# A change to a kernel

A Trainium2 kernel in Tile for eight cores. Each change is traced through the code before it is run; then its result is given, and at the end why.

## The inputs

From the reference program:

~~~python
kernel_name = 'mk_decoder_preln_d1_seqx_r4_095a4c'
~~~

The reference program's inputs, by name, type and shape, before any split over the cores:

~~~text
x: bfloat16 [4, 1024, 256]
ctx_1024: bfloat16 [4, 77, 256]
L0_attn_qkv_w: bfloat16 [768, 256]
L0_attn_qkv_b: bfloat16 [768]
L0_attn_out_w: bfloat16 [256, 256]
L0_attn_out_b: bfloat16 [256]
L0_xattn_Wq: bfloat16 [256, 256]
L0_xattn_bq: bfloat16 [256]
L0_xattn_Wk: bfloat16 [256, 256]
L0_xattn_bk: bfloat16 [256]
L0_xattn_Wv: bfloat16 [256, 256]
L0_xattn_bv: bfloat16 [256]
L0_xattn_Wo: bfloat16 [256, 256]
L0_xattn_bo: bfloat16 [256]
L0_ffn_W_router: bfloat16 [256, 8]
L0_ffn_b_router: bfloat16 [8]
L0_ffn_W1: bfloat16 [8, 256, 1024]
L0_ffn_b1: bfloat16 [8, 1024]
L0_ffn_W2: bfloat16 [8, 1024, 256]
L0_ffn_b2: bfloat16 [8, 256]
~~~

## The kernel

This version passes the check below. Lines that stand in the diff are not repeated here, as marked.

~~~python
import ml_dtypes
import numpy as np
import concourse.bass as bass
from concourse import mybir
from concourse.kernels.custom_comms.mesh import tile_mesh_allgather_device
from contextlib import ExitStack
BF = mybir.dt.bfloat16
F32 = mybir.dt.float32
AF = mybir.ActivationFunctionType
OP = mybir.AluOpType
AX = mybir.AxisListType
D, H, DH = 256, 16, 16
S, SQ, CTX = 1024, 512, 77
NE, FF = 8, 1024
I32 = mybir.dt.int32
PSUM = bass.MemoryType.PSUM
CHUNKS = ((0, 256), (256, 256))
def input_shard_spec():
    return {
        "x": (("core_a", "core_b"), None, None),
        "ctx_1024": (("core_a", "core_b"), None, None),
    }
def _tables():
    il = np.arange(128)
    q = np.zeros((128, SQ))
    kown = np.zeros((128, SQ))
    koth = np.zeros((2, 128, SQ))
    for j in range(4):
        for qb in range(4):
            sl = slice(128 * qb, 128 * qb + 128)
            q[32 * j + 16 + qb, sl] = 1
            q[32 * j + 20 + qb, sl] = 1
            q[32 * j + 24 + qb, sl] = il
            for lb in range(4):
                kl = slice(128 * lb, 128 * lb + 128)
                for tab, dist in ((kown, lb - qb), (koth[0], lb + 4 - qb), (koth[1], lb - 4 - qb)):
                    s = np.sign(dist)
                    tab[32 * j + 16 + qb, kl] = -4 * 128 * abs(dist)
                    tab[32 * j + 20 + qb, kl] = -4 * s * il
                    tab[32 * j + 24 + qb, kl] = 4 * s
        kown[32 * j + 28 : 32 * j + 30] = 1
        koth[:, 32 * j + 28 : 32 * j + 30] = 1
    slope = np.zeros((128, 4))
    for t in range(4):
        for j in range(4):
            slope[32 * j + 16 : 32 * j + 28, t] = 0.5 ** (4 * t + j)
            slope[32 * j + 28 : 32 * j + 32, t] = 1
    dist = np.abs(il[:, None] - il[None, :]).astype(np.float32)
    selb = np.zeros((128, 4))
    for j in range(4):
        selb[32 * j + 16, j] = 1
    return q, kown, koth, slope, dist, selb
def kernel(tc, ins, outs):
    nc = tc.nc
    ins = {k: v[:] for k, v in ins.items()}
    out = outs[0][:].rearrange("b s d -> (b s) d")
    bf = lambda a: np.ascontiguousarray(a).astype(ml_dtypes.bfloat16)
    tq, tko, tkx, tslope, tdist, tselb = _tables()
    c_id = nc.inline_tensor(bf(np.eye(128)), name="c_id")
    c_q = nc.inline_tensor(bf(tq), name="c_q")
    c_ko = nc.inline_tensor(bf(tko), name="c_ko")
    c_kx = nc.inline_tensor(bf(tkx), name="c_kx")
    c_sl = nc.inline_tensor(tslope.astype(np.float32), name="c_sl")
    c_selb = nc.inline_tensor(bf(tselb), name="c_selb")
    def nosync(a, b):
        tc.add_manual_dep(a.ins, b.ins.name, mybir.DependencyInfo(mybir.DependencyClass.NoSync, mybir.DependencyReason.DATA), reason="order")
    def sync(a, b):
        tc.add_manual_dep(a.ins, b.ins.name, mybir.DependencyInfo(mybir.DependencyClass.Sync, mybir.DependencyReason.DATA), reason="order")
    with ExitStack() as es:
        cst = es.enter_context(tc.tile_pool(name="cst", bufs=1))
        wk = es.enter_context(tc.tile_pool(name="wk", bufs=2))
# ... lines 72 to 77 stand in the diff
            return ps2.tile(shape, dt, name=name, tag="sp")
        def pt(shape, dt, name):
            return ps1.tile(shape, dt, name=name, tag="ps1")
        def ac(shape, dt, name):
            return ps1.tile(shape, dt, name=name, tag="acc")
        flip = [0]
        def mix(shape, dt, name):
            flip[0] ^= 1
            return (pt if flip[0] else ac)(shape, dt, name)
        def order(insts):
            for a, b in zip(insts, insts[1:]):
                nosync(b, a)
            return insts[-1]
        xt = C([128, 8, D], BF, "xt")
        wqkv = C([128, 6, D], BF, "wqkv")
        ident = C([128, 128], BF, "ident")
        qtab = C([128, SQ], BF, "qtab")
        ktab = C([128, 2, SQ], BF, "ktab")
        slope = C([128, 4], F32, "slope")
        x = ins["x"]
        half = nc.sync.snap(nc.sync.partition_id() % 2)
        last_sp = order([
            nc.sync.dma_start(xt[:, 0:4, :], x[0, bass.ds(half * 512, 512), :].rearrange("(t p) d -> p t d", p=128)),
            nc.sync.dma_start(xt[:, 4:8, :], x[0, bass.ds((1 - half) * 512, 512), :].rearrange("(t p) d -> p t d", p=128)),
            nc.sync.dma_start(ktab[:, 1, :], c_kx[bass.ds(half, 1)].rearrange("o p s -> p (o s)")),
        ])
        order([
            nc.scalar.dma_start(ident[:], c_id[:]),
            nc.scalar.dma_start(wqkv[:], ins["L0_attn_qkv_w"].rearrange("(i p) d -> p i d", p=128)),
            nc.scalar.dma_start(qtab[:], c_q[:]),
            nc.scalar.dma_start(ktab[:, 0, :], c_ko[:]),
        ])
        rq = C([128, 128], BF, "rq")
        nc.vector.memset(rq[0:32, :], 0.0)
        qb = ins["L0_attn_qkv_b"].rearrange("(t j w e) -> t j w e", t=4, j=4, w=3)
        disti = C([128, 128], I32, "disti")
        dist = C([128, 128], F32, "dist")
        last_pool = order([
            nc.gpsimd.iota(disti[:], [[1, 128]], base=0, channel_multiplier=-1),
            nc.gpsimd.dma_start(rq[0:4, :].rearrange("t (j e) -> t j e", j=4)[:, :, 0:16], qb[:, :, 0, :]),
            nc.gpsimd.dma_start(slope[:], c_sl[:]),
            nc.gpsimd.dma_start(rq[4:8, :].rearrange("t (j e) -> t j e", j=4)[:, :, 0:16], qb[:, :, 2, :]),
        ])
        di = nc.vector.scalar_tensor_tensor(dist[:], disti[:], -1.0, disti[:], OP.mult, OP.max)
        wqT = C([128, 2, H, 32], BF, "wqT")
        wkT = C([128, 2, H, 32], BF, "wkT")
        wvT = C([128, 2, H, DH], BF, "wvT")
        vaug = C([128, 8, H, 32], BF, "vaug")
        nc.gpsimd.memset(wqT[:, :, :, 16:32], 0.0)
        nc.gpsimd.memset(wkT[:, :, :, 16:32], 0.0)
        nc.gpsimd.memset(vaug[:, :, :, 16:32], 1.0)
        mhalf = C([128, 4], F32, "mhalf")
        nc.vector.memset(mhalf[:], -0.5)
        def rsqrt(mv, n, tag):
            y = wk.tile([128, n], F32, name=tag + "y", tag="rs_y")
# ... lines 133 to 139 stand in the diff
                a = nc.vector.bn_stats(st[:, i, :], src(i))
                if after is not None:
                    nosync(a, after)
            for i in range(n):
                nc.vector.bn_aggr(mv[:, i, :], st[:, i, :])
            rs = rsqrt(mv, n, name)
            if "s" in norm:
                nb = wk.tile([128, n], F32, name=name + "_nb", tag="ln_nb")
                nc.vector.scalar_tensor_tensor(nb[:], mv[:, :, 0], -1.0, rs[:], OP.mult, OP.mult)
            xn = wk.tile([128, n, D], BF, name=name + "_xn", tag="ln_xn")
            last = None
            for j, e in enumerate(evac):
                p = ps([128, 2, 256], BF, name + "_T")
                for k in range(2):
                    i = 2 * j + k
                    if norm[i] == "v":
                        last = nc.vector.tensor_scalar(xn[:, i, :], src(i), mv[:, i, 0:1], rs[:, i : i + 1], OP.subtract, OP.mult)
# ... lines 157 to 173 stand in the diff
        ex = C([128, H, 128], BF, "ex")
        def ex_heads(t):
            for h in range(4 * t, 4 * t + 4):
                nc.scalar.activation(ex[:, h, :], dist[:], AF.Exp, scale=-(0.5**h))
        ex_heads(0)
# ... lines 179 to 185 stand in the diff
            nc.scalar.copy(wvT[:, c], pv[:, :, 2, :])
# ... lines 187 to 193 stand in the diff
        kT = C([128, 4, 2, 512], BF, "kT")
        xnT = C([128, 2, S], BF, "xnT")
# ... lines 196 to 221 stand in the diff
        outb1 = C([1, D], BF, "outb1")
        brb = C([128, NE], BF, "brb")
        bo1 = C([1, D], BF, "bo1")
        woutr = C([128, 2, D], BF, "woutr")
        xw = {n: C([128, 2, D], BF, "x" + n) for n in ("Wq", "Wk", "Wv", "Wo")}
        ctxr = C([CTX, D], BF, "ctxr")
        wrt = C([128, 2, NE], BF, "wrt")
        b2t = C([NE, D], BF, "b2t")
        ones1 = C([1, 128], BF, "ones1")
        nc.gpsimd.memset(ones1[:], 1.0)
        w1 = C([128, NE, 2, FF], BF, "w1")
        w2 = C([128, NE, 8, D], BF, "w2")
        cols_in = [(rows[64 + 2 * i : 66 + 2 * i, :], ins["L0_xattn_" + n].rearrange("(c f) -> c f", f=128)) for i, n in enumerate(("bq", "bk", "bv"))]
        order([last_sp] + [nc.sync.dma_start(d, s) for d, s in [
            (woutr[:], ins["L0_attn_out_w"].rearrange("(c p) d -> p c d", p=128)),
            (xw["Wo"][:], ins["L0_xattn_Wo"].rearrange("(c p) d -> p c d", p=128)),
            (ctxr[:], ins["ctx_1024"][0]),
            (xw["Wk"][:], ins["L0_xattn_Wk"].rearrange("(c p) d -> p c d", p=128)),
            (xw["Wq"][:], ins["L0_xattn_Wq"].rearrange("(c p) d -> p c d", p=128)),
            (xw["Wv"][:], ins["L0_xattn_Wv"].rearrange("(c p) d -> p c d", p=128)),
            (bo1[:], ins["L0_xattn_bo"].partition_broadcast(1)),
            (outb1[:], ins["L0_attn_out_b"].partition_broadcast(1)),
            (rows[0:64, :], ins["L0_ffn_b1"].rearrange("e (c f) -> (e c) f", f=128)),
        ] + cols_in])
        def late_loads(after):
            ld = [
                (selb[:], c_selb[:]),
                (brb[:], ins["L0_ffn_b_router"].partition_broadcast(128)),
                (wrt[:], ins["L0_ffn_W_router"].rearrange("(c p) e -> p c e", p=128)),
                (b2t[:], ins["L0_ffn_b2"]),
            ]
            for e in range(NE):
                ld.append((w1[:, e], ins["L0_ffn_W1"][e].rearrange("(c p) f -> p c f", p=128)))
                ld.append((w2[:, e], ins["L0_ffn_W2"][e].rearrange("(c p) d -> p c d", p=128)))
            prev = None
            for d, s in ld:
                a = nc.sync.dma_start(d, s)
                sync(a, after)
                if prev is not None:
                    nosync(a, prev)
                prev = a
        woT = C([128, 4, 2, 128], BF, "woT")
        xWoT = C([128, 2, D], BF, "xWoT")
        gT = C([128, 2, CTX], BF, "gT")
        kbr = C([1, CTX], BF, "kbr")
        vo = C([CTX, D], BF, "vo")
        outr = C([1, D], BF, "outr")
        cols = C([128, 72], F32, "cols")
        colsb = C([128, 72], BF, "colsb")
        b1c = lambda e, f: cols[:, e * 8 + f : e * 8 + f + 1]
        bqc = lambda c: colsb[:, 64 + c : 65 + c]
        bkc = lambda c: colsb[:, 66 + c : 67 + c]
        bvc = lambda c: colsb[:, 68 + c : 69 + c]
        def late_weights(pt, cp):
            wop = C([128, 2, 4, 4, 32], BF, "wop")
            nc.gpsimd.memset(wop[:], 0.0)
            for c in range(2):
                nc.gpsimd.tensor_copy(wop[:, c, :, :, 0:16], woutr[:, c, :].rearrange("p (t j e) -> p t j e", t=4, j=4))
# ... lines 280 to 308 stand in the diff
            nT = C([128, 2, D], BF, "nT")
            uvec = C([128, 2], BF, "uvec")
            wvec = C([128, 2], F32, "wvec")
            for lw, rw, dst in ((xw["Wk"], xw["Wq"], mT), (xw["Wv"], xWoT, nT)):
# ... lines 313 to 439 stand in the diff
        def middle(q0, Q, ps, norm):
            t0, nt = q0 // 128, Q // 128
            rs = res[:, t0 : t0 + nt, :]
            p = ps([128, nt, D], F32, "op")
# ... lines 444 to 451 stand in the diff
            layernorm(lambda i: res[:, t0 + i, :], nt, "ln2", ps, norm, "v", xn2T[:])
            yield
            p = ps([128, nt, CTX], F32, "xs")
# ... lines 455 to 462 stand in the diff
            px = wk.tile([128, nt, CTX], BF, name="px")
            ls = wk.tile([128, nt], F32, name="ls")
            for i in range(nt):
                nc.scalar.activation(px[:, i, :], p[:, i, :], AF.Exp, bias=nm[:, i : i + 1], scale=1.0 / 16, accum_out=ls[:, i : i + 1])
            nc.vector.reciprocal(ls[:], ls[:])
            for i in range(nt):
                nc.vector.tensor_scalar(px[:, i, :], px[:, i, :], ls[:, i : i + 1], None, OP.mult)
# ... lines 470 to 484 stand in the diff
            yield
# ... lines 486 to 492 stand in the diff
            nm = wk.tile([128, nt], F32, name="nm2")
            ee = wk.tile([128, nt, NE], F32, name="ee")
            s2 = wk.tile([128, nt], F32, name="s2")
            wmb = wk.tile([128, nt, NE], BF, name="wmb")
            for i in range(nt):
                nc.vector.max(m8[:, i, :], lg[:, i, :])
            nc.vector.tensor_scalar(nm[:], m8[:, :, 0], -1.0, None, OP.mult)
            for i in range(nt):
                nc.scalar.activation(ee[:, i, :], lg[:, i, :], AF.Exp, bias=nm[:, i : i + 1])
                nc.vector.scalar_tensor_tensor(wm[:, t0 + i, :], lg[:, i, :], m8[:, i, 1:2], ee[:, i, :], OP.is_ge, OP.mult, accum_out=s2[:, i : i + 1])
            nc.vector.reciprocal(s2[:], s2[:])
            for i in range(nt):
                nc.vector.tensor_scalar(wm[:, t0 + i, :], wm[:, t0 + i, :], s2[:, i : i + 1], None, OP.mult)
            nc.vector.tensor_copy(wmb[:], wm[:, t0 : t0 + nt, :])
# ... lines 507 to 519 stand in the diff
            tts = range(q0 // 128, (q0 + Q) // 128)
            g = 512 // Q
            for e in range(NE):
                hT = wk.tile([128, 8, Q], BF, name="hT")
                for f0 in range(0, 8, 2):
# ... lines 525 to 531 stand in the diff
                            nc.scalar.activation(hT[:, f, :], p[:, i, :], AF.Relu, bias=b1c(e, f))
                        else:
                            nc.vector.tensor_scalar(hT[:, f, :], p[:, i, :], b1c(e, f), 0.0, OP.add, OP.max)
                    yield
# ... lines 536 to 542 stand in the diff
        def gather(q0, Q, k):
            nt = Q // 128
            mine = C([128, nt * D], BF, "mine%d" % k)
            every = C([128, 8, nt * D], BF, "every%d" % k)
            nc.vector.tensor_copy(mine[:], res[:, q0 // 128 : q0 // 128 + nt, :].rearrange("p t d -> p (t d)"))
            tile_mesh_allgather_device(tc, every[:], mine[:], "R p f -> S p R f", replica_groups=[list(range(8))])
            o = out.rearrange("(r t p) d -> p r t d", r=8, p=128)
# ... lines 550 to 582 stand in the diff
        pull(ga, 999)
        gather(*CHUNKS[0], 0)
        pull(experts(*CHUNKS[1], big), 999)
        gather(*CHUNKS[1], 1)
~~~

## The check

Each version is built for the chip and then run in the instruction-level simulator with its race detector on. The run must end, and the outputs must be finite and agree with the reference within bounds. A version can fail by a data race, a semaphore race, a deadlock, NaN or inf, wrong values, a read of memory that it has not written, or a refusal by the build. The simulator fills memory that was never written with NaN and refuses most reads of bytes that still belong to an earlier tile. Tile gives a tile its slot at its first write; tiles of one tag take their slots in the order in which the code first writes them, while other ready work may be reordered; a deadlock over slots is found when the kernel is built.

## Change 1, to the kernel above

~~~diff
--- before.py
+++ after.py
@@ -72,6 +72,20 @@
         pp = es.enter_context(tc.tile_pool(name="pp", bufs=8))
         ps2 = es.enter_context(tc.tile_pool(name="ps2", bufs=3, space=PSUM))
         ps1 = es.enter_context(tc.tile_pool(name="ps1", bufs=1, space=PSUM))
+        class Te:
+            chain = False
+            last = None
+            def _do(self, f, a, k):
+                i = f(*a, **k)
+                if self.chain and self.last is not None:
+                    nosync(i, self.last)
+                self.last = i if self.chain else None
+                return i
+            def matmul(self, *a, **k):
+                return self._do(nc.tensor.matmul, a, k)
+            def transpose(self, *a, **k):
+                return self._do(nc.tensor.transpose, a, k)
+        te = Te()
         def C(shape, dt, name):
             return cst.tile(shape, dt, name=name)
         def big(shape, dt, name):
@@ -133,7 +147,7 @@
             nc.vector.tensor_scalar(y[:], mv[:, :, 1], 1e-5, None, OP.add)
             nc.gpsimd.tensor_tensor(y[:], y[:], mhalf[:, 0:n], OP.pow)
             return y
-        def layernorm(src, n, name, ps, norm, evac, dstT, after=None, first=None):
+        def layernorm_steps(src, n, name, ps, norm, evac, dstT, after=None, first=None):
             st = wk.tile([128, n, 6], F32, name=name + "_st", tag="ln_st")
             mv = wk.tile([128, n, 2], F32, name=name + "_mv", tag="ln_mv")
             for i in range(n):
@@ -157,17 +171,21 @@
                     else:
                         nc.scalar.activation(xn[:, i, :], src(i), AF.Identity, bias=nb[:, i : i + 1], scale=rs[:, i : i + 1])
                     for c in range(2):
-                        t = nc.tensor.transpose(p[:, c, 128 * k : 128 * k + 128], xn[:, i, 128 * c : 128 * c + 128], ident[:])
+                        t = te.transpose(p[:, c, 128 * k : 128 * k + 128], xn[:, i, 128 * c : 128 * c + 128], ident[:])
                         if first is not None:
                             nosync(t, first)
                 (nc.vector.tensor_copy if e == "v" else nc.scalar.copy)(dstT[:, :, 256 * j : 256 * j + 256], p[:])
-            return xn, last
+                yield last
+        def layernorm(*a, **k):
+            for last in layernorm_steps(*a, **k):
+                pass
+            return last
         warm = C([128, 512], BF, "warm")
         nc.vector.memset(warm[:], 1.0)
         def warm_up(n, after=None):
             wps = ac([128, 512], F32, "wps")
             for _ in range(n):
-                m = nc.tensor.matmul(wps[:], warm[:, 0:128], warm[:], start=True, stop=True)
+                m = te.matmul(wps[:], warm[:, 0:128], warm[:], start=True, stop=True)
                 if after is not None:
                     nosync(m, after)
         warm_up(6)
@@ -179,7 +197,7 @@
         for c in range(2):
             p = big([128, 6 * 128], BF, "wT")
             for i in range(6):
-                nc.tensor.transpose(p[:, 128 * i : 128 * i + 128], wqkv[:, i, 128 * c : 128 * c + 128], ident[:])
+                te.transpose(p[:, 128 * i : 128 * i + 128], wqkv[:, i, 128 * c : 128 * c + 128], ident[:])
             pv = p[:].rearrange("p (h w e) -> p h w e", h=H, w=3)
             nc.scalar.copy(wqT[:, c, :, 0:16], pv[:, :, 0, :])
             nc.scalar.copy(wkT[:, c, :, 0:16], pv[:, :, 1, :])
@@ -187,7 +205,7 @@
         qcol = C([128, 4], F32, "qcol")
         vcolb = C([128, 4], BF, "vcolb")
         p = pt([128, 32], BF, "rqT")
-        rqt = nc.tensor.transpose(p[:], rq[0:32, :], ident[0:32, 0:32])
+        rqt = te.transpose(p[:], rq[0:32, :], ident[0:32, 0:32])
         nc.scalar.copy(qcol[:], p[:, 0:4])
         nc.scalar.copy(vcolb[:], p[:, 4:8])
         qT = C([128, 4, SQ], BF, "qT")
@@ -196,26 +214,19 @@
         def prep_q(t, lo=0, n=512, ps=None):
             p = (ps or pt)([128, n], F32, "qp")
             for c in range(2):
-                nc.tensor.matmul(p[:], wqT[:, c, 4 * t : 4 * t + 4, :].rearrange("p h e -> p (h e)"), xnT[:, c, lo : lo + n], start=c == 0, stop=c == 1)
+                te.matmul(p[:], wqT[:, c, 4 * t : 4 * t + 4, :].rearrange("p h e -> p (h e)"), xnT[:, c, lo : lo + n], start=c == 0, stop=c == 1)
             nc.vector.scalar_tensor_tensor(qT[:, t, lo : lo + n], p[:], qcol[:, t : t + 1], qtab[:, lo : lo + n], OP.add, OP.add)
         def prep_k(t, hf, lo=0, n=512, ps=None):
             p = (ps or pt)([128, n], F32, "kp")
             for c in range(2):
-                nc.tensor.matmul(p[:], wkT[:, c, 4 * t : 4 * t + 4, :].rearrange("p h e -> p (h e)"), xnT[:, c, 512 * hf + lo : 512 * hf + lo + n], start=c == 0, stop=c == 1)
+                te.matmul(p[:], wkT[:, c, 4 * t : 4 * t + 4, :].rearrange("p h e -> p (h e)"), xnT[:, c, 512 * hf + lo : 512 * hf + lo + n], start=c == 0, stop=c == 1)
             nc.vector.scalar_tensor_tensor(kT[:, t, hf, lo : lo + n], ktab[:, hf, lo : lo + n], slope[:, t : t + 1], p[:], OP.mult, OP.add)
         def prep_v(kb, ps=None, cp=None):
             p = (ps or pt)([128, 2, 256], F32, "vp")
             for i in range(2):
                 for c in range(2):
-                    nc.tensor.matmul(p[:, i, :], xnT[:, c, 128 * (kb + i) : 128 * (kb + i) + 128], wvT[:, c].rearrange("p h e -> p (h e)"), start=c == 0, stop=c == 1)
+                    te.matmul(p[:, i, :], xnT[:, c, 128 * (kb + i) : 128 * (kb + i) + 128], wvT[:, c].rearrange("p h e -> p (h e)"), start=c == 0, stop=c == 1)
             (cp or nc.vector.tensor_copy)(vaug[:, kb : kb + 2, :, 0:16], p[:].rearrange("p i (h e) -> p i h e", h=H))
-        def prep_vv(kb):
-            p = big([128, 4, 256], F32, "vp2")
-            for i in range(4):
-                for c in range(2):
-                    nc.tensor.matmul(p[:, i, :], xnT[:, c, 128 * (kb + i) : 128 * (kb + i) + 128], wvT[:, c].rearrange("p h e -> p (h e)"), start=c == 0, stop=c == 1)
-            for h, cp in ((0, nc.vector.tensor_copy), (2, nc.scalar.copy if kb == 0 else nc.vector.tensor_copy)):
-                cp(vaug[:, kb + h : kb + h + 2, :, 0:16], p[:, h : h + 2, :].rearrange("p i (h e) -> p i h e", h=H))
         rows = C([128, 128], BF, "rows")
         nc.vector.memset(rows[:], 0.0)
         selb = C([128, 4], BF, "selb")
@@ -280,29 +291,29 @@
             p = pt([128, 4, 256], BF, "wT2")
             for t in range(4):
                 for i in range(2):
-                    nc.tensor.transpose(p[:, t, 128 * i : 128 * i + 128], wop[:, i, t].rearrange("p j e -> p (j e)"), ident[:])
+                    te.transpose(p[:, t, 128 * i : 128 * i + 128], wop[:, i, t].rearrange("p j e -> p (j e)"), ident[:])
             cp(woT[:].rearrange("p t c o -> p t (c o)"), p[:])
             yield
             p = pt([1, D], F32, "obp")
             for t in range(4):
-                nc.tensor.matmul(p[:], vcolb[:, t : t + 1], woT[:, t].rearrange("p c o -> p (c o)"), start=t == 0, stop=t == 3)
+                te.matmul(p[:], vcolb[:, t : t + 1], woT[:, t].rearrange("p c o -> p (c o)"), start=t == 0, stop=t == 3)
             nc.vector.tensor_tensor(outr[:], p[:], outb1[:], OP.add)
             yield
             p = pt([128, 128], BF, "rowsT")
-            nc.tensor.transpose(p[:], rows[:], ident[:])
+            te.transpose(p[:], rows[:], ident[:])
             cp(cols[:], p[:, 0:72])
             cp(colsb[:], p[:, 0:72])
             yield
             p = pt([128, 2, 256], BF, "wT2")
             for c in range(2):
                 for i in range(2):
-                    nc.tensor.transpose(p[:, c, 128 * i : 128 * i + 128], xw["Wo"][:, i, 128 * c : 128 * c + 128], ident[:])
+                    te.transpose(p[:, c, 128 * i : 128 * i + 128], xw["Wo"][:, i, 128 * c : 128 * c + 128], ident[:])
             cp(xWoT[:], p[:])
             yield
             ctxT = C([128, 2, CTX], BF, "ctxT")
             p = pt([128, 2, CTX + 1], BF, "ctxp")
             for c in range(2):
-                nc.tensor.transpose(p[:, c, 0:CTX], ctxr[:, 128 * c : 128 * c + 128], ident[0:CTX, 0:CTX])
+                te.transpose(p[:, c, 0:CTX], ctxr[:, 128 * c : 128 * c + 128], ident[0:CTX, 0:CTX])
             cp(ctxT[:], p[:, :, 0:CTX])
             yield
             mT = C([128, 2, D], BF, "mT")
@@ -313,127 +324,138 @@
                 p = pt([128, 2, D], F32, "mp")
                 for a in range(2):
                     for c in range(2):
-                        nc.tensor.matmul(p[:, a, :], lw[:, c, 128 * a : 128 * a + 128], rw[:, c, :], start=c == 0, stop=c == 1)
+                        te.matmul(p[:, a, :], lw[:, c, 128 * a : 128 * a + 128], rw[:, c, :], start=c == 0, stop=c == 1)
                 cp(dst[:], p[:])
                 yield
             p = pt([128, 4], F32, "up")
             for a in range(2):
                 for c in range(2):
-                    nc.tensor.matmul(p[:, a : a + 1], xw["Wk"][:, c, 128 * a : 128 * a + 128], bqc(c), start=c == 0, stop=c == 1)
+                    te.matmul(p[:, a : a + 1], xw["Wk"][:, c, 128 * a : 128 * a + 128], bqc(c), start=c == 0, stop=c == 1)
             for a in range(2):
                 for c in range(2):
-                    nc.tensor.matmul(p[:, 2 + a : 3 + a], xw["Wq"][:, c, 128 * a : 128 * a + 128], bkc(c), start=c == 0, stop=c == 1)
+                    te.matmul(p[:, 2 + a : 3 + a], xw["Wq"][:, c, 128 * a : 128 * a + 128], bkc(c), start=c == 0, stop=c == 1)
             cp(uvec[:], p[:, 0:2])
             cp(wvec[:], p[:, 2:4])
             yield
             p = pt([128, 2, CTX], F32, "gp")
             for a in range(2):
                 for c in range(2):
-                    nc.tensor.matmul(p[:, a, :], mT[:, c, 128 * a : 128 * a + 128], ctxT[:, c, :], start=c == 0, stop=c == 1)
+                    te.matmul(p[:, a, :], mT[:, c, 128 * a : 128 * a + 128], ctxT[:, c, :], start=c == 0, stop=c == 1)
             for a in range(2):
                 nc.vector.tensor_scalar(gT[:, a, :], p[:, a, :], wvec[:, a : a + 1], None, OP.add)
             yield
             p = pt([1, CTX], F32, "kbp")
             for c in range(2):
-                nc.tensor.matmul(p[:], uvec[:, c : c + 1], ctxT[:, c, :], start=c == 0, stop=c == 1)
+                te.matmul(p[:], uvec[:, c : c + 1], ctxT[:, c, :], start=c == 0, stop=c == 1)
             cp(kbr[:], p[:])
             yield
             c2 = C([1, D], BF, "c2")
             p = pt([1, D], F32, "c2p")
             for c in range(2):
-                nc.tensor.matmul(p[:], bvc(c), xWoT[:, c, :], start=c == 0, stop=c == 1)
+                te.matmul(p[:], bvc(c), xWoT[:, c, :], start=c == 0, stop=c == 1)
             nc.vector.tensor_tensor(c2[:], p[:], bo1[:], OP.add)
             yield
             p = pt([CTX, D], F32, "vop")
             for c in range(2):
-                nc.tensor.matmul(p[:], ctxT[:, c, :], nT[:, c, :], start=c == 0, stop=False)
-            nc.tensor.matmul(p[:], ones1[:, 0:CTX], c2[:], start=False, stop=True)
+                te.matmul(p[:], ctxT[:, c, :], nT[:, c, :], start=c == 0, stop=False)
+            te.matmul(p[:], ones1[:, 0:CTX], c2[:], start=False, stop=True)
             cp(vo[:], p[:])
             yield
         warm_up(7, rqt)
-        _, ln_a = layernorm(lambda i: xt[:, i, :], 4, "ln1a", mix, "vvvv", "vs", xnT[:, :, 0:512], after=di, first=rqt)
+        ln_a = layernorm(lambda i: xt[:, i, :], 4, "ln1a", mix, "vvvv", "vs", xnT[:, :, 0:512], after=di, first=rqt)
         prep_q(0, ps=pt)
         prep_k(0, 0, ps=ac)
         def ln_other():
-            layernorm(lambda i: xt[:, 4 + i, :], 4, "ln1b", pt, "svsv", "sv", xnT[:, :, 512:1024], after=ln_a)
+            return layernorm_steps(lambda i: xt[:, 4 + i, :], 4, "ln1b", pt, "vvvv", "vv", xnT[:, :, 512:1024], after=ln_a)
         attT = C([128, 4, SQ], BF, "attT")
-        chain = [None]
-        def pe_block(insts):
-            if chain[0] is not None:
-                nosync(insts[0], chain[0])
-            chain[0] = insts[-1]
-        def attention(q0, Q, hooks):
-            nk = 512 // Q
-            nb = 8 // nk
-            batches = [(t, b) for t in range(4) for b in range(nb)]
-            live = {}
-            accs = {}
-            def scores(n):
-                t, b = batches[n]
-                sps = [big([128, 2, nk, Q], F32, "sp") for _ in range(2)]
-                mm = []
-                for kk in range(nk):
-                    kb = b * nk + kk
-                    for j in range(4):
-                        r = 32 * j
-                        mm.append(nc.tensor.matmul(sps[j // 2][:, j % 2, kk, :], kT[r : r + 32, t, kb // 4, 128 * (kb % 4) : 128 * (kb % 4) + 128], qT[r : r + 32, t, q0 : q0 + Q], start=True, stop=True, skip_group_check=True))
-                pe_block(mm)
-                live[n] = sps
-            def exps(n):
-                t, b = batches[n]
-                out = []
-                for pr, sp in enumerate(live[n]):
-                    pe = pp.tile([128, 2, nk, Q], BF, name="pe")
-                    a = nc.scalar.activation(pe[:], sp[:], AF.Exp, scale=0.25)
-                    for kk in range(nk):
-                        kb = b * nk + kk
-                        o = 128 * kb - q0
-                        if 0 <= o < Q:
-                            h0 = 4 * t + 2 * pr
-                            nc.gpsimd.tensor_tensor(pe[:, :, kk, o : o + 128], pe[:, :, kk, o : o + 128], ex[:, h0 : h0 + 2, :], OP.mult)
-                    out.append(pe)
-                live[n] = out
-                return a
-            def pv(n):
-                t, b = batches[n]
-                if b == 0:
-                    accs[t] = ps1.tile([128, Q], F32, name="acc", tag="acc")
-                acc = accs[t]
-                pes = live.pop(n)
-                mm = []
-                for kk in range(nk):
-                    kb = b * nk + kk
-                    for j in range(4):
-                        mm.append(nc.tensor.matmul(acc[32 * j : 32 * j + 32, :], vaug[:, kb, 4 * t + j, :], pes[j // 2][:, j % 2, kk, :], start=kb == 0, stop=kb == 7, skip_group_check=True))
-                pe_block(mm)
-                if b == nb - 1:
-                    finish(t)
-            def finish(t):
-                acc = accs.pop(t)
-                oraw = wk.tile([128, Q], BF, name="oraw")
-                nc.vector.tensor_copy(oraw[:], acc[:])
-                nq = Q // 128
-                p = pt([128, Q + 4 * nq], F32, "lb")
-                for i in range(nq):
-                    nc.tensor.matmul(p[:, Q + 4 * i : Q + 4 * i + 4], oraw[:, 128 * i : 128 * i + 128], selb[:], start=True, stop=True)
-                rl = wk.tile([128, nq, 4], F32, name="rl")
-                nc.vector.tensor_scalar(rl[:].rearrange("p n j -> p (n j)"), p[:, Q : Q + 4 * nq], 1e-30, 0.0, OP.subtract, OP.max)
-                rlb = wk.tile([128, nq, 4, 32], BF, name="rlb")
-                nc.vector.reciprocal(rl[:], rl[:])
-                nc.vector.tensor_copy(rlb[:], rl[:].unsqueeze(3).to_broadcast([128, nq, 4, 32]))
-                for i in range(nq):
-                    nc.tensor.matmul(p[:, 128 * i : 128 * i + 128], rlb[:, i].rearrange("p j e -> p (j e)"), ident[:], start=True, stop=True)
-                nc.vector.tensor_tensor(attT[:, t, q0 : q0 + Q], oraw[:], p[:, 0:Q], OP.mult)
+        N = 32
+        batches = [(ch, t, b) for ch in range(2) for t in range(4) for b in range(4)]
+        live = {}
+        accs = {}
+        oraws = {}
+        def scores(n):
+            ch, t, b = batches[n]
+            q0 = 256 * ch
+            sps = [big([128, 2, 2, 256], F32, "sp") for _ in range(2)]
+            for kk in range(2):
+                kb = 2 * b + kk
+                for j in range(4):
+                    r = 32 * j
+                    te.matmul(sps[j // 2][:, j % 2, kk, :], kT[r : r + 32, t, kb // 4, 128 * (kb % 4) : 128 * (kb % 4) + 128], qT[r : r + 32, t, q0 : q0 + 256], start=True, stop=True, skip_group_check=True)
+            live[n] = sps
+        def exps(n):
+            ch, t, b = batches[n]
+            out = []
+            for pr, sp in enumerate(live[n]):
+                pe = pp.tile([128, 2, 2, 256], BF, name="pe")
+                a = nc.scalar.activation(pe[:], sp[:], AF.Exp, scale=0.25)
+                for kk in range(2):
+                    o = 128 * (2 * b + kk) - 256 * ch
+                    if 0 <= o < 256:
+                        h0 = 4 * t + 2 * pr
+                        (nc.gpsimd, nc.vector)[pr].tensor_tensor(pe[:, :, kk, o : o + 128], pe[:, :, kk, o : o + 128], ex[:, h0 : h0 + 2, :], OP.mult)
+                out.append(pe)
+            live[n] = out
+            return a
+        def pv(n):
+            ch, t, b = batches[n]
+            if b == 0:
+                accs[0] = ps1.tile([128, 2, 256], F32, name="acc", tag="acc")
+            acc = accs[0]
+            pes = live.pop(n)
+            for kk in range(2):
+                kb = 2 * b + kk
+                for j in range(4):
+                    te.matmul(acc[32 * j : 32 * j + 32, 0, :], vaug[:, kb, 4 * t + j, :], pes[j // 2][:, j % 2, kk, :], start=kb == 0, stop=kb == 7, skip_group_check=True)
+            if b == 3:
+                oraw = wk.tile([128, 256], BF, name="oraw")
+                nc.vector.tensor_copy(oraw[:], acc[:, 0, :])
+                oraws[4 * ch + t] = oraw
+        def dummy(n):
+            for _ in range(n):
+                te.matmul(accs[0][:, 1, :], warm[:, 0:128], warm[:, 0:256], start=False, stop=False, skip_group_check=True)
+        def norm_a(g):
+            p = pt([128, 8], F32, "lp")
+            for i in range(2):
+                te.matmul(p[:, 4 * i : 4 * i + 4], oraws[g][:, 128 * i : 128 * i + 128], selb[:], start=True, stop=True)
+            rl = wk.tile([128, 8], F32, name="rl")
+            nc.vector.tensor_scalar(rl[:], p[:], 1e-30, 0.0, OP.subtract, OP.max)
+            nc.vector.reciprocal(rl[:], rl[:])
+            rlb = wk.tile([128, 2, 4, 32], BF, name="rlb")
+            nc.vector.tensor_copy(rlb[:], rl[:].rearrange("p (n j) -> p n j", n=2).unsqueeze(3).to_broadcast([128, 2, 4, 32]))
+            oraws[g] = (oraws[g], rlb)
+        def norm_b(g):
+            oraw, rlb = oraws.pop(g)
+            p = pt([128, 256], F32, "rb")
+            for i in range(2):
+                te.matmul(p[:, 128 * i : 128 * i + 128], rlb[:, i].rearrange("p j e -> p (j e)"), ident[:], start=True, stop=True)
+            ch, t = divmod(g, 4)
+            nc.vector.tensor_tensor(attT[:, t, 256 * ch : 256 * ch + 256], oraw[:], p[:], OP.mult)
+        def attention(first, main, dum):
+            te.chain = True
             scores(0)
-            for n in range(len(batches)):
-                if n + 1 < len(batches):
+            for n in range(N + 2):
+                if n < N:
+                    a = exps(n)
+                    if n == 0:
+                        late_loads(a)
+                if n >= 6 and n % 4 == 2:
+                    norm_a(n // 4 - 1 if n < N + 2 else 7)
+                if n >= 7 and n % 4 == 3:
+                    norm_b(n // 4 - 1)
+                for f in first.get(n, ()):
+                    f()
+                if n >= 2:
+                    pv(n - 2)
+                for f in main.get(n, ()):
+                    f()
+                if n + 1 < N:
+                    if n >= 2:
+                        dummy(dum(n))
                     scores(n + 1)
-                a = exps(n)
-                if n >= 1:
-                    pv(n - 1)
-                for f in hooks.get(n, ()):
-                    f(a)
-            pv(len(batches) - 1)
+            te.chain = False
+            norm_a(7)
+            norm_b(7)
         res = C([128, 4, D], F32, "res")
         wm = C([128, 4, NE], F32, "wm")
         xn3T = C([128, 2, SQ], BF, "xn3T")
@@ -444,8 +466,8 @@
             for i in range(nt):
                 tsl = slice(q0 + 128 * i, q0 + 128 * i + 128)
                 for t in range(4):
-                    nc.tensor.matmul(p[:, i, :], attT[:, t, tsl], woT[:, t].rearrange("p c o -> p (c o)"), start=t == 0, stop=False)
-                nc.tensor.matmul(p[:, i, :], ones1[:], outr[:], start=False, stop=True)
+                    te.matmul(p[:, i, :], attT[:, t, tsl], woT[:, t].rearrange("p c o -> p (c o)"), start=t == 0, stop=False)
+                te.matmul(p[:, i, :], ones1[:], outr[:], start=False, stop=True)
                 nc.vector.tensor_tensor(res[:, t0 + i, :], p[:, i, :], xt[:, t0 + i, :], OP.add)
             yield
             xn2T = wk.tile([128, 2, Q], BF, name="xn2T")
@@ -455,8 +477,8 @@
             for i in range(nt):
                 tsl = slice(128 * i, 128 * i + 128)
                 for c in range(2):
-                    nc.tensor.matmul(p[:, i, :], xn2T[:, c, tsl], gT[:, c, :], start=c == 0, stop=False)
-                nc.tensor.matmul(p[:, i, :], ones1[:, 0:128], kbr[:], start=False, stop=True)
+                    te.matmul(p[:, i, :], xn2T[:, c, tsl], gT[:, c, :], start=c == 0, stop=False)
+                te.matmul(p[:, i, :], ones1[:, 0:128], kbr[:], start=False, stop=True)
             nm = wk.tile([128, nt], F32, name="nm")
             nc.vector.tensor_reduce(nm[:], p[:], AX.X, OP.max)
             nc.vector.tensor_scalar(nm[:], nm[:], -1.0 / 16, None, OP.mult)
@@ -470,15 +492,15 @@
             yield
             p = ps([CTX, nt, 128], BF, "pxT")
             for i in range(nt):
-                nc.tensor.transpose(p[:, i, :], px[:, i, :], ident[:])
+                te.transpose(p[:, i, :], px[:, i, :], ident[:])
             pxT = wk.tile([CTX, nt, 128], BF, name="pxTs")
             nc.vector.tensor_copy(pxT[:], p[:])
             yield
             p = ps([128, nt, D], F32, "xo")
             for i in range(nt):
                 for c in range(2):
-                    nc.tensor.matmul(p[:, i, :], xn2T[:, c, 128 * i : 128 * i + 128], xWoT[:, c, :], start=c == 0, stop=False)
-                nc.tensor.matmul(p[:, i, :], pxT[:, i, :], vo[:], start=False, stop=True)
+                    te.matmul(p[:, i, :], xn2T[:, c, 128 * i : 128 * i + 128], xWoT[:, c, :], start=c == 0, stop=False)
+                te.matmul(p[:, i, :], pxT[:, i, :], vo[:], start=False, stop=True)
                 nc.vector.tensor_tensor(res[:, t0 + i, :], p[:, i, :], res[:, t0 + i, :], OP.add)
             yield
             layernorm(lambda i: res[:, t0 + i, :], nt, "ln3", ps, norm, "v", xn3T[:, :, q0 : q0 + Q])
@@ -486,7 +508,7 @@
             p = ps([128, nt, NE], F32, "lg")
             for i in range(nt):
                 for c in range(2):
-                    nc.tensor.matmul(p[:, i, :], xn3T[:, c, q0 + 128 * i : q0 + 128 * i + 128], wrt[:, c, :], start=c == 0, stop=c == 1)
+                    te.matmul(p[:, i, :], xn3T[:, c, q0 + 128 * i : q0 + 128 * i + 128], wrt[:, c, :], start=c == 0, stop=c == 1)
             lg = wk.tile([128, nt, NE], F32, name="lgs")
             nc.vector.tensor_tensor(lg[:], p[:], brb[:].unsqueeze(1).to_broadcast([128, nt, NE]), OP.add)
             m8 = wk.tile([128, nt, 8], F32, name="m8")
@@ -507,13 +529,13 @@
             yield
             p = ps([NE, nt, 128], BF, "wmp")
             for i in range(nt):
-                nc.tensor.transpose(p[:, i, :], wmb[:, i, :], ident[:])
+                te.transpose(p[:, i, :], wmb[:, i, :], ident[:])
             wmT = wk.tile([NE, nt, 128], BF, name="wmT")
             nc.vector.tensor_copy(wmT[:], p[:])
             yield
             p = ps([128, nt, D], F32, "b2p")
             for i in range(nt):
-                nc.tensor.matmul(p[:, i, :], wmT[:, i, :], b2t[:], start=True, stop=True)
+                te.matmul(p[:, i, :], wmT[:, i, :], b2t[:], start=True, stop=True)
             nc.vector.tensor_tensor(rs, p[:], rs, OP.add)
             yield
         def experts(q0, Q, ps):
@@ -525,7 +547,7 @@
                     p = ps([128, 2, Q], F32, "hp")
                     for i in range(2):
                         for c in range(2):
-                            nc.tensor.matmul(p[:, i, :], w1[:, e, c, 128 * (f0 + i) : 128 * (f0 + i) + 128], xn3T[:, c, q0 : q0 + Q], start=c == 0, stop=c == 1)
+                            te.matmul(p[:, i, :], w1[:, e, c, 128 * (f0 + i) : 128 * (f0 + i) + 128], xn3T[:, c, q0 : q0 + Q], start=c == 0, stop=c == 1)
                     for i in range(2):
                         f = f0 + i
                         if i and ps is not pt:
@@ -536,7 +558,7 @@
                 p = ps([128, 2, D], F32, "yp")
                 for i, tt in enumerate(tts):
                     for f in range(8):
-                        nc.tensor.matmul(p[:, i, :], hT[:, f, 128 * i : 128 * i + 128], w2[:, e, f, :], start=f == 0, stop=f == 7)
+                        te.matmul(p[:, i, :], hT[:, f, 128 * i : 128 * i + 128], w2[:, e, f, :], start=f == 0, stop=f == 7)
                 for i, tt in enumerate(tts):
                     nc.vector.scalar_tensor_tensor(res[:, tt, :], p[:, i, :], wm[:, tt, e : e + 1], res[:, tt, :], OP.mult, OP.add)
                 yield
@@ -550,33 +572,43 @@
             for r in range(8):
                 eng = (nc.sync, nc.scalar)[r % 2]
                 eng.dma_start(o[:, r, q0 // 128 : q0 // 128 + nt, :], every[:, r, :].rearrange("p (t d) -> p t d", t=nt))
-        lw = late_weights(pt, nc.vector.tensor_copy)
-        hooks = {
-            0: [lambda a: late_loads(a), lambda a: prep_vv(0), lambda a: ln_other(), lambda a: prep_k(0, 1)],
-            1: [lambda a: prep_q(1, ps=pt), lambda a: prep_vv(4)],
-            2: [lambda a: prep_k(1, 0)],
-            3: [lambda a: prep_k(1, 1), lambda a: ex_heads(1)],
-            4: [lambda a: prep_q(2)],
-            5: [lambda a: prep_k(2, 0)],
-            6: [lambda a: prep_k(2, 1)],
-            7: [lambda a: prep_q(3), lambda a: ex_heads(2)],
-            8: [lambda a: prep_k(3, 0)],
-            9: [lambda a: prep_k(3, 1), lambda a: ex_heads(3)],
-        }
-        for n in range(10, 16):
-            hooks[n] = [lambda a: pull(lw, 2)]
         def pull(g, n):
             for _ in range(n):
                 if next(g, "end") == "end":
                     return False
             return True
+        lw = late_weights(pt, nc.vector.tensor_copy)
         def chain_a():
             yield from middle(*CHUNKS[0], pt, "vv")
             yield from experts(*CHUNKS[0], pt)
         ga = chain_a()
-        attention(*CHUNKS[0], hooks)
-        pull(lw, 99)
-        attention(*CHUNKS[1], {n: [lambda a: pull(ga, 1 if n < 8 else 2)] for n in range(0, 16)})
+        lno = ln_other()
+        first = {
+            0: [lambda: prep_v(0, ac, nc.scalar.copy)],
+            1: [lambda: prep_v(2, ac)],
+            2: [lambda: prep_q(1)],
+            3: [lambda: prep_v(4)],
+        }
+        main = {
+            0: [lambda: pull(lno, 1)],
+            1: [lambda: pull(lno, 1), lambda: prep_k(0, 1), lambda: ex_heads(1)],
+            2: [lambda: prep_k(1, 0)],
+            3: [lambda: prep_v(6)],
+            4: [lambda: prep_k(1, 1)],
+            5: [lambda: prep_q(2), lambda: ex_heads(2)],
+            6: [lambda: prep_k(2, 0)],
+            7: [lambda: prep_k(2, 1)],
+            8: [lambda: prep_q(3)],
+            9: [lambda: prep_k(3, 0), lambda: ex_heads(3)],
+            10: [lambda: prep_k(3, 1)],
+        }
+        for n in range(11, 18):
+            main[n] = [lambda: pull(lw, 2)]
+        main[18] = [lambda: pull(lw, 99)]
+        for n in range(20, 32):
+            first[n] = [lambda: pull(ga, 1)]
+            main[n] = [lambda: pull(ga, 1)]
+        attention(first, main, lambda n: 2)
         gb = middle(*CHUNKS[1], big, "vs")
         while pull(gb, 1):
             pull(ga, 3)
~~~

### Trace

1. Hunks in order.
   - Wrapper `Te`: with `chain` on, each TensorE instruction gets a NoSync edge to the one before.
   - `layernorm` becomes the generator `layernorm_steps` plus a driver. `xn` is no longer returned.
   - Preparation code and `late_weights` issue through `te`. `prep_vv` is removed.
   - `ln_other` returns a generator with norm "vvvv", evac "vv", tag `ps1`.
   - Attention becomes one loop over 32 batches. `pv` lags by two, `acc` is [128, 2, 256] F32, and `dummy` writes `acc[:, 1, :]`.
   - The diagonal multiply of the second head pair moves to VectorE. `finish` becomes `norm_a` and `norm_b`.
   - `middle` and `experts` use `te`. The hooks become the dicts `first` and `main`.

2. PSUM space. `big([128, 2, 2, 256], F32)` is 4096 bytes, two banks, and three buffers make six. `ps1` and `acc` take one bank each: `acc` is 2*256*4 = 2048 bytes, and `lp` (32 bytes) and `rb` (1024 bytes) fit one bank. The total is eight banks. In SBUF, `oraw`, `rl` and `rlb` keep their earlier 256-query sizes and no pool gains a buffer.

3. Generator. Is anything used before it exists? The first `pull(lno, 1)` runs all statistics, rsqrt, j=0 and its evacuation, then yields. The second does j=1. `ln_a` receives the last yielded `last`, a `tensor_scalar` instruction since norm is "vvvv", so `nosync(a, after)` gets an object. The "vvvv" norm skips `nb`, and no "s" branch reads it. `pull` is defined before `attention` is called.

4. `xnT`, `kT` and `qT`. Before the loop stand `prep_q(0)` and `prep_k(0, 0)`.
   - scores(1) at n=0 needs kb 2,3 in half 0: present.
   - scores(2) at n=1 needs `kT[:, 0, 1]`. main[1] pulls the second LN step and then runs `prep_k(0, 1)`, before `scores(n + 1)`.
   - scores(4) at n=3: `prep_q(1)` at n=2 and `prep_k(1, 0)` at n=2.
   - scores(6) at n=5: `prep_k(1, 1)` at n=4.
   - scores(8) at n=7: `prep_q(2)` at 5, `prep_k(2, 0)` at 6. scores(10) at n=9: `prep_k(2, 1)` at 7.
   - scores(12) at n=11: 8 and 9. scores(14) at n=13: 10.
   - scores(16..31) use columns 256..511, which the 512-wide `prep_q` wrote.

5. `vaug`. `pv(0)` at n=2 reads kb 0,1 from `prep_v(0, ac, nc.scalar.copy)` at n=0. `pv(1)` at n=3 reads kb 2,3 from n=1. `pv(2)` at n=4 reads kb 4,5 from first[3], whose `xnT` columns 512..767 come from the LN step at n=0. `pv(3)` at n=5 reads kb 6,7 from main[3], fed by the LN step at n=1. The ones in columns 16:32 were memset earlier. The scalar copy's source and destination are both [128, 2, 16, 16]. All four loads stand ahead of their reads.

6. Diagonal factors. For chunk 0 the range test is true at b=0 only, so exps(4), (8), (12) need heads of t=1,2,3, written at n=1, 5 and 9. For chunk 1 it is true at b=1. `(nc.gpsimd, nc.vector)[pr]` operates on SBUF bf16 with both inputs starting at partition 0, so neither GpSimd's ban on PSUM nor the quadrant hazard applies.

7. `pe` slots. Batches n, n-1 and n-2 are live just before `pv(n-2)`: six tiles of eight. The `sp` slots: scores(n+1) takes two of three and waits only for exps(n), which stands earlier in the code. No chain edge leads back to that exp.

8. Row tiles. scores uses row tiles 32j. `[:, j % 2, kk, :]` steps 512 fp32, one bank, per j%2, and `sps[j // 2]` separates the rest. Each row tile owns its bank, so concurrent row tiles never share one.

9. `dummy`. Does the extra write spoil the accumulator? At n=2, `pv(0)` issues kb=0 with start on all four quadrants, then kb=1 without. The Trainium skill's page "PSUM — Partial Sum Buffer" says a first matmul clears the written bits of the whole 2 KiB bank on the quadrants it touches, and that later matmuls set bits only for their own columns. The dummy, without start, finds clear bits in columns 256..511 and overwrites them. The next ones add 128 each, finite. Columns 0..255 keep bits and data, so `pv(1)` adds correctly. A start inside the dummy would have cleared the written bits of the partial sums, but `start=False` is written.

10. Does the dummy meet VectorE in that bank? At n=5, `pv(3)` has b=3 and `nc.vector.tensor_copy(oraw[:], acc[:, 0, :])` reads the bank, then two dummies write it. They are accesses to one tile in one bank by two engines, which the framework serialises. The dummy waits for the copy, which waits for earlier pv matmuls and dummies. At n=6 the new `acc` waits for the old tile's dummies, earlier on the chain. No cycle.

11. Does another `acc`-tag tile get between? The loop's `ac` uses are at n=0 and n=1, before the first `ps1.tile(... tag="acc")` at n=2. `dummy` runs for n=2..30, so `accs[0]` always exists, and its tile is replaced only at the next b=0 batch.

12. Normalisation indices. `oraws[g]` is set at n=4g+5. `norm_a(g)` runs at 4g+6 (n=6..30 for g=0..6), and `norm_b(g)` at 4g+7 (n=7..31). g=7 is set at n=33 and handled after the loop. The `else 7` is never taken, since the range stops at 33. `oraw(g)` is last read at 4g+7, so two buffers suffice.

13. Layouts. `lp` column 4*i+j matches "(n j)" with n=2. `rlb` is [128, 2, 4, 32]. Multiplying by identity gives rows (j e) and columns q, matching `oraw`. Each matmul there is start and stop with disjoint columns. `selb` is loaded by `late_loads(a)` at n=0, ahead of n=6, and those DMAs wait for exp(0).

14. Weights and chunk A. `late_weights` prints 12 yields (5 up to `ctxT`, 2 for `mT` and `nT`, then up, gp, kbp, c2p, vop), and n=11..17 gives 14 pulls, so `woT`, `gT` and `vo` exist by n=18. `pull(ga, 1)` begins at n=20, and `norm_b(3)`, which completes chunk 0 of `attT`, is at n=19. During attention `ga` gets 24 pulls. Some lines of `middle` are left out, but their hunks show only the `te` replacement.

15. Chain against the single `ps1` slot. Does any generator hold a `ps1` tile across a yield? Printed pieces evacuate before yielding: `cp(...)` in late_weights, both activations in `experts`, the LN copy, `res` additions. So a chained instruction from another source waits only for readers of earlier code. `te.last` resets outside the chain, so no stale edge is added.

16. Weighing. No missing producer, wrong index, slot cycle or illegal operand emerged. The riskiest new access is the startless write to the fresh half `acc[:, 1, :]`. It closes on `start=kb == 0` in `pv`, which clears the bank first, and on nothing reading that half. A small doubt remains over how the build or simulator views such a write. The forecast is that the version passes.

Verdict before the run: it passes the check (chance of passing: 82 in 100).

### Result

The version passed the check.

## Why change 1 passed

A near version read memory that it had not written, or went out of bounds:

~~~text
concourse.bass_interp.WorkerFailure: Worker process crashed during simulation: 1 (exit code 1), 2 (exit code 1), 3 (exit code 1), 4 (exit code 1), 5 (exit code 1), 6 (exit code 1), 7 (exit code 1), 8 (exit code 1)
Worker 1 raised RuntimeError: Attempt to read data for sbuf tensor ex_151 (id: 21) accessed memory that's uninitialized
(The other workers' errors are in this exception's `raised`, and on stderr.)
~~~

From that version to this one:

~~~diff
--- before.py
+++ after.py
@@ -414,5 +414,5 @@
         def dummy(n):
             for _ in range(n):
-                te.matmul(accs[0][:, 1, :], warm[:, 0:128], warm[:, 0:256], start=True, stop=True, skip_group_check=True)
+                te.matmul(accs[0][:, 1, :], warm[:, 0:128], warm[:, 0:256], start=False, stop=False, skip_group_check=True)
         def norm_a(g):
             p = pt([128, 8], F32, "lp")
@@ -592,14 +592,14 @@
         main = {
             0: [lambda: pull(lno, 1)],
-            1: [lambda: pull(lno, 1), lambda: prep_k(0, 1)],
+            1: [lambda: pull(lno, 1), lambda: prep_k(0, 1), lambda: ex_heads(1)],
             2: [lambda: prep_k(1, 0)],
             3: [lambda: prep_v(6)],
-            4: [lambda: prep_k(1, 1), lambda: ex_heads(1)],
-            5: [lambda: prep_q(2)],
+            4: [lambda: prep_k(1, 1)],
+            5: [lambda: prep_q(2), lambda: ex_heads(2)],
             6: [lambda: prep_k(2, 0)],
             7: [lambda: prep_k(2, 1)],
-            8: [lambda: prep_q(3), lambda: ex_heads(2)],
-            9: [lambda: prep_k(3, 0)],
-            10: [lambda: prep_k(3, 1), lambda: ex_heads(3)],
+            8: [lambda: prep_q(3)],
+            9: [lambda: prep_k(3, 0), lambda: ex_heads(3)],
+            10: [lambda: prep_k(3, 1)],
         }
         for n in range(11, 18):
~~~

The place most easily broken is the order in which `ex` is written and read. In `exps(n)` the diagonal multiply reads `ex[:, h0 : h0 + 2, :]` with `h0 = 4 * t + 2 * pr`. For chunk 0 it runs at b=0 only, so at n=0, 4, 8 and 12 for t=0, 1, 2, 3. `exps(n)` stands ahead of `main[n]` in the same trip, so the heads must come from an earlier trip. This version runs `ex_heads(1)` in main[1], `ex_heads(2)` in main[5] and `ex_heads(3)` in main[9], after `ex_heads(0)` before the loop.

The near version had `ex_heads(1)` in main[4] and `ex_heads(2)` in main[8], each behind the exps of its own trip. The message names `ex_151` as uninitialized. It gives no head or instruction; the first such read is likely exps(4), heads 4 to 7. Its `ex_heads(3)` in main[10] was in time for n=12. The rule comes from the code order and the message.

The near version's dummy also had `start=True`. By the PSUM skill page that clears the written bits of the whole bank, so the next `pv` matmul on `acc[:, 0, :]` would overwrite its partial sum. `start=False` prevents this. That fault on its own was not run.

On a chip. No chip run of this version is shown, and a pass in the simulator leaves that open.

The trace in hindsight. The forecast was right. Step 6 decided it: reads at n=4, 8, 12 against writes at n=1, 5, 9. Step 9 covers the other line that differs. Step 2's passage "`oraw`, `rl` and `rlb` keep their earlier 256-query sizes and no pool gains a buffer" holds, since the old code ran `finish` with Q = 256. It only leaves out that the "ln_nb" tile of ln1b goes away with "vvvv". Step 14's counts hold: 12 yields, 14 pulls, 24 pulls of `ga`. The result settles the doubt in step 16 about the startless write, for the simulator only. Step 14 rested partly on left-out lines of `middle`.

To carry over. When a software-pipelined loop is rescheduled through per-trip hook tables, compute for each table slice the first trip that reads it and check that its writer stands in an earlier trip or ahead of the read within that trip. For filler matmuls on columns of their own in an open accumulator's bank and quadrants, check that they carry no start flag.
